# A change to a kernel

A Trainium2 kernel in raw Bass. Each change is traced through the code before it is run; then its result is given, and at the end why.

## The inputs

The reference program's inputs, by name, type and shape:

~~~text
x: float32 [8, 112, 256]
ctx_1024: float32 [8, 375, 256]
mask_Bx1xSxS2_ik1: int32 [8, 1, 112, 375]
L0_attn_Wa_w: float32 [256, 256]
L0_attn_Wa_b: float32 [256]
L0_attn_Wb_w: float32 [256, 256]
L0_attn_Wb_b: float32 [256]
L0_attn_Wo_w: float32 [256, 256]
L0_attn_Wo_b: float32 [256]
L0_attn_C_w: float32 [256, 256]
L0_attn_C_b: float32 [256]
L0_attn_ln_g: float32 [256]
L0_attn_ln_b: float32 [256]
L0_attn_f1_w: float32 [1024, 256]
L0_attn_f1_b: float32 [1024]
L0_attn_f2_w: float32 [256, 1024]
L0_attn_f2_b: float32 [256]
L0_attn_p_w: float32 [256, 256]
L0_attn_p_b: float32 [256]
L0_attn_head_weights: float32 [16]
L0_xattn_Wq: float32 [256, 256]
L0_xattn_bq: float32 [256]
L0_xattn_Wk: float32 [256, 256]
L0_xattn_bk: float32 [256]
L0_xattn_Wv: float32 [256, 256]
L0_xattn_bv: float32 [256]
L0_ffn_w_router: float32 [256, 8]
L0_ffn_w_gating: float32 [256, 8]
L0_ffn_w_gate: float32 [8, 256, 1024]
L0_ffn_w_up: float32 [8, 256, 1024]
L0_ffn_w_down: float32 [8, 1024, 256]
~~~

## The kernel

This version passes the check below. Parts that the changes do not touch are left out, as marked.

~~~python
import concourse.bass as bass
from concourse import mybir
from contextlib import ExitStack
F32 = mybir.dt.float32
F32R = mybir.dt.float32r
I32 = mybir.dt.int32
ALU = mybir.AluOpType
ACT = mybir.ActivationFunctionType
AX = mybir.AxisListType
B, S, D = 8, 112, 256
SK = 375
H, DH = 16, 16
P = 128
KB = D // P
T = B * S
HALF = T // 2
BH = B // 2
FF = 1024
NF = FF // P
E = 8
KT, NK = 125, 3
HH = H // KB
HG = 4
VW = DH + 1
RING = 4
LEAD = RING - 1
LN_EPS = 1e-5
MASKED = -1e30
W_A, W_B, W_O, W_C, W_P, W_Q, W_K, W_V = range(8)
C_A, C_B, C_Q, C_K, C_F1, C_F2 = 0, 2, 4, 6, 8, 16
R_C, R_O, R_HEAD, R_G, R_B, R_P, R_V = range(7)
GATE_SCALE = 10.0 / (1.0 + 1.4901161193847656e-08)
TB = (0, 0, 2, 4, 4, 6, 0, 2)
ZB = (6, 0)
def decoder_layer(nc, x, context, mask, square, ff1, ff2, columns, rows, router, gate, up, down, constants, out):
    ctx = ExitStack()
    with ctx:
        def sb(name, shape, dt=F32, to=ctx):
            return to.enter_context(nc.sbuf_tensor(name, shape, dt))
        def sem(name):
            return ctx.enter_context(nc.semaphore(name))
        xs = sb("xs", [S, B, D])
        xpb = sb("xpb", [S, B, D])
        consts = sb("consts", [P, P + HH])
        cols = sb("cols", [P, 18])
        rowv = sb("rowv", [KT, 7, D])
        wsq = sb("wsq", [P, 8, KB, D])
# ... lines 48 to 56 left out
        qhi = sb("qhi", [P, KB, T], F32R)
        qlo = sb("qlo", [P, KB, T], F32R)
        ident = consts[:, 0:P]
        headmask = consts[:, P:P + HH]
        cw_dram = nc.dram_tensor("cw_dram", (E, T), F32, kind="Internal").ap()
        bank = ctx.enter_context(nc.psum_tensor("bank", [P, 8, 512], F32))
        one = ctx.enter_context(ExitStack())
# ... lines 64 to 79 left out
        one.close()
        two = ctx.enter_context(ExitStack())
        cxt = sb("cxt", [P, 2, KB, SK], to=two)
        khi = sb("khi", [P, 2, KB, SK + 1], F32R, to=two)
        klo = sb("klo", [P, 2, KB, SK + 1], F32R, to=two)
        vs = sb("vs", [KT, 2, NK, H, VW], to=two)
        mask_in = sb("mask_in", [S, 2, SK], I32, to=two)
        mbias = sb("mbias", [S, 2, SK + 1], F32R, to=two)
        some = sb("some", [S, 2, 1], to=two)
        qbh = sb("qbh", [P, 2, KB, HH, S], F32R, to=two)
        qbl = sb("qbl", [P, 2, KB, HH, S], F32R, to=two)
        smax = sb("smax", [S, 2, H], to=two)
        scored = sb("scored", [S, 2, SK], to=two)
        diag = sb("diag", [S, KB, HH, S], F32R, to=two)
        irep = sb("irep", [S, HG, S], F32R, to=two)
        minus = sb("minus", [S, KT + 1], F32R, to=two)
        prob = sb("prob", [KT, KB, NK, HH * S], to=two)
        osum = sb("osum", [S, H], to=two)
        orec = sb("orec", [S, H], to=two)
# ... lines 99 to 135 left out
        p_done, x1_ready, q_done, q_float, q_ready = (
            sem("p_done"), sem("x1_ready"), sem("q_done"), sem("q_float"), sem("q_ready"))
        kv_done, khi_ready, kv_out, mb_ready, mb_some = (
            sem("kv_done"), sem("khi_ready"), sem("kv_out"), sem("mb_ready"), sem("mb_some"))
        qb_ready, s_done, max_ready, diag_ready = (
            sem("qb_ready"), sem("s_done"), sem("max_ready"), sem("diag_ready"))
        st_done, exp_done, pv_done, o_out, o_step = (
            sem("st_done"), sem("exp_done"), sem("pv_done"), sem("o_out"), sem("o_step"))
        att_consts = sem("att_consts")
# ... lines 145 to 147 left out
        w_hi, w_lo, g_done, u_done, silu_ready, h_float, hhi_ready, h_split = map(
            sem, ("w_hi", "w_lo", "g_done", "u_done", "silu_ready", "h_float", "hhi_ready", "h_split"))
        chunk_used, y_out, acc_done, fin_done, fin_out = map(
            sem, ("chunk_used", "y_out", "acc_done", "fin_done", "fin_out"))
        START = ((st_done, 1), (kv_out, 1), (max_ready, 2), (exp_done, 2), (pv_done, 2), (o_out, 1),
                 (diag_ready, 3), (chunk_used, RING), (silu_ready, 1), (h_float, 2), (h_split, 1),
                 (y_out, 1), (acc_done, 1))
        def started(s):
            return sum(n for other, n in START if other is s)
        def at(eng, s, count):
            eng.wait_ge(s, count + started(s))
        def at_all(eng, *counts):
            for s, n in counts:
                at(eng, s, n)
                eng.sem_inc(passed, 1)
        def begin(eng, *sems):
            for s in sems:
                eng.sem_inc(s, started(s))
        def half(b):
            return slice(b * HALF, (b + 1) * HALF)
        def seq(b):
            return slice(b * S, (b + 1) * S)
        def pair(n):
            return bank[:, n:n + 2, 0:HALF]
# ... lines 172 to 174 left out
        def raw_part(slot, what):
            if what < 2:
                return raw[:, slot, what * 4 * D:(what + 1) * 4 * D].rearrange("p (k f) -> p k f", k=KB)
            return raw[:, slot, 8 * D:12 * D].rearrange("p (n d) -> p n d", n=4)
        def raw_chunk(slot, n, what):
            if what < 2:
                return raw_part(slot, what)[:, :, n * P:(n + 1) * P]
            return raw_part(slot, 2)[:, n, :]
        def chunk(w, r, what):
            part = w[:, r, what * 2 * P:(what + 1) * 2 * P]
            return part.rearrange("p (k f) -> p k f", k=KB) if what < 2 else part
        block = ctx.enter_context(nc.Block())
        @block.sync
        def _(sp):
            xv = x.rearrange("s (n b) d -> n s b d", n=2)
            sp.dma_start(xs[:, 0:BH, :], xv[0]).then_inc(in_x[0], 16)
            sp.dma_start(consts[:, :], constants).then_inc(in_consts, 16)
            sp.dma_start(cols[:, :], columns).then_inc(in_consts, 16)
            sp.dma_start(xs[:, BH:B, :], xv[1]).then_inc(in_x[1], 16)
            sp.dma_start(wsq[:, W_A:W_B + 1, :, :], square[:, W_A:W_B + 1, :, :]).then_inc(in_ab, 16)
            sp.dma_start(wsq[:, W_O:W_C + 1, :, :], square[:, W_O:W_C + 1, :, :]).then_inc(in_oc, 16)
            sp.dma_start(rowv[:, :, :], rows.rearrange("r d -> (r d)").partition_broadcast(KT)
                         .rearrange("s (r d) -> s r d", r=7)).then_inc(in_rows, 16)
            sp.dma_start(raw[:, 0, 0:KB * FF], ff1.rearrange("p k f -> p (k f)")).then_inc(in_ff[0], 16)
            sp.dma_start(raw[:, 1, 0:NF * D], ff2.rearrange("p n d -> p (n d)")).then_inc(in_ff[1], 16)
            sp.dma_start(wsq[:, W_P:W_Q + 1, :, :], square[:, W_P:W_Q + 1, :, :]).then_inc(in_pq, 16)
            sp.dma_start(wsq[:, W_K:W_V + 1, :, :], square[:, W_K:W_V + 1, :, :]).then_inc(in_kv, 16)
            sp.dma_start(wrt[:, :, :], router).then_inc(in_router, 16)
            def load_experts(e, s):
                f = slice(s * FF // 2, (s + 1) * FF // 2)
                n = slice(s * NF // 2, (s + 1) * NF // 2)
                sp.dma_start(raw_part(s, 0), gate_v[e, :, :, f]).then_inc(in_w[s], 16)
                sp.dma_start(raw_part(s, 1), up_v[e, :, :, f]).then_inc(in_w[s], 16)
                sp.dma_start(raw_part(s, 2), down_v[e, :, n, :]).then_inc(in_w[s], 16)
            def load_batch(b, s):
                sp.dma_start(cxt[:, s, :, :], context[b]).then_inc(in_ctx[s], 16)
                sp.dma_start(mask_in[:, s, :], mask[b]).then_inc(in_mask[s], 16)
            sp.wait_ge(ffw_hi, 4)
            sp.wait_ge(ffw_lo, 4)
            load_experts(0, 0)
            load_experts(0, 1)
            sp.wait_ge(q_ready, 2)
            load_batch(0, 0)
            load_batch(1, 1)
            with sp.Fori(0, 3) as i:
                for s in range(2):
                    at_all(sp, (kv_done, 5 * (2 * i + s) + 5), (mb_ready, 2 * i + s + 1))
                    load_batch(2 * i + 2 + s, s)
            with sp.Fori(1, E) as e:
                for s in range(2):
                    at_all(sp, (w_hi, 8 * (e - 1) + 4 * s + 4), (w_lo, 8 * (e - 1) + 4 * s + 4))
                    load_experts(e, s)
            ov = out.rearrange("b s d -> s b d")
            for n in range(4):
                sp.wait_ge(fin_out, n + 1)
                sp.dma_start(ov[:, 2 * n:2 * n + 2, :], xs[:, 2 * n:2 * n + 2, :]).then_inc(out_done, 16)
            sp.wait_ge(out_done, 64)
        @block.gpsimd
        def _(pool):
            count = [0]
            def link(ins):
                count[0] += 1
                ins.then_inc(pool_step, 1)
                pool.wait_ge(pool_step, count[0])
            begin(pool, diag_ready, acc_done)
            link(pool.memset(nhalf[:, :], -0.5))
            def rsqrt(ln, h):
                pool.wait_ge(var_ready, 2 * ln + h + 1)
                bs = slice(h * BH, (h + 1) * BH)
                pool.tensor_tensor(rstd[:, ln, bs], var[:, ln, bs], nhalf[:, bs], ALU.pow).then_inc(rstd_ready, 1)
            rsqrt(0, 0)
            rsqrt(0, 1)
            for n, (hi, lo) in enumerate(((w1hi, w1lo), (w2hi, w2lo))):
                for c in range(2):
                    pool.wait_ge(ffw_hi, 2 * n + c + 1)
                    src = raw[:, n, c * FF:(c + 1) * FF]
                    pool.tensor_tensor(lo[:, c, :], src, hi[:, c, :].bitcast(F32), ALU.subtract).then_inc(ffw_lo, 1)
            for ln in (1, 2):
                rsqrt(ln, 0)
                rsqrt(ln, 1)
            def spread(b, s):
                for k in range(KB):
                    for dst, src in ((qbh, qhi), (qbl, qlo)):
                        q = src[:, k, bass.ds(b * S, S)].bitcast(F32).unsqueeze(1).to_broadcast([P, HH, S])
                        m = headmask.unsqueeze(2).to_broadcast([P, HH, S])
                        pool.tensor_tensor(dst[:, s, k, :, :], q, m, ALU.mult).then_inc(qb_ready, 1)
            def diagonals(b, s, first=False):
                for k in range(KB):
                    at(pool, max_ready, H * b + HH * (k + 1))
                    if not first:
                        at(pool, st_done, 6 * (b - 1) + 3 * (k + 1))
                    i = ident[0:S, 0:S].unsqueeze(1).to_broadcast([S, HH, S])
                    m = smax[:, s, k * HH:(k + 1) * HH].unsqueeze(2).to_broadcast([S, HH, S])
                    pool.tensor_tensor(diag[:, k, :, :], i, m, ALU.mult).then_inc(diag_ready, 1)
            pool.wait_ge(q_ready, 2)
            spread(0, 0)
            diagonals(0, 0, True)
            def attend(b, s):
                at(pool, st_done, 6 * b)
                spread(b + 1, 1 - s)
                diagonals(b + 1, 1 - s)
            with pool.Fori(0, 3) as i:
                for s in range(2):
                    attend(2 * i + s, s)
            attend(6, 0)
            def split_low(e, n):
                at(pool, w_hi, 8 * e + n + 1)
                for what in range(3):
                    ins = pool.tensor_tensor(chunk(wlo, n % RING, what), raw_chunk(n // 4, n % 4, what),
                                             chunk(whi, n % RING, what).bitcast(F32), ALU.subtract)
                ins.then_inc(w_lo, 1)
            def accumulate(e):
                for m in range(KB):
                    at(pool, y_out, KB * e + m + 1)
                    at(pool, acc_done, KB * e + m)
                    pool.tensor_tensor(acc[:, m, :], acc[:, m, :], yw[:, m, :], ALU.add).then_inc(acc_done, 1)
            for n in range(LEAD):
                split_low(0, n)
# ... lines 293 to 298 left out
            for n in range(LEAD):
                split_low(1, n)
            def expert(e, more):
                accumulate(e - 1)
                for n in range(LEAD, NF):
                    split_low(e, n)
                if more:
                    for n in range(LEAD):
                        split_low(e + 1, n)
# ... lines 308 to 310 left out
            accumulate(E - 1)
        @block.scalar
        def _(act):
            begin(act, exp_done, silu_ready)
            def turn_out(n, dst):
                act.wait_ge(turned, n + 1)
                act.activation(dst, pair(TB[n]), ACT.Copy).then_inc(turned_out, 1)
            turn_out(0, nT[:, :, half(0)])
            turn_out(1, nT[:, :, half(1)])
            act.wait_ge(in_consts, 32)
            for h in range(2):
                for m in range(KB):
                    act.wait_ge(ab_done, 4 * h + m + 1)
                    act.activation(aT[:, m, half(h)], bank[:, 2 + m, 0:HALF], ACT.Tanh,
                                   bias=cols[:, C_A + m:C_A + m + 1]).then_inc(a_ready, 1)
            for n, hi in enumerate((w1hi, w2hi)):
                act.wait_ge(in_ff[n], 16)
                for c in range(2):
                    act.activation(hi[:, c, :], raw[:, n, c * FF:(c + 1) * FF], ACT.Copy).then_inc(ffw_hi, 1)
            act.wait_ge(h_ready, 4)
            turn_out(2, uT[:, :, half(0)])
            turn_out(3, uT[:, :, half(1)])
            for n in range(NF):
# ... lines 334 to 336 left out
                act.activation(fT[:, n % 2, :].rearrange("p (h t) -> p h t", h=2), pair(2 * (n % 2)), ACT.Gelu,
                               bias=cols[:, C_F1 + n:C_F1 + n + 1]).then_inc(gelu_ready, 1)
            turn_out(4, nT[:, :, half(0)])
            turn_out(5, nT[:, :, half(1)])
            def key_high(b, s, k):
                act.wait_ge(kv_done, 5 * b + k + 1)
                act.activation(khi[:, s, k, 0:SK], bank[:, 7, 0:SK], ACT.Identity,
                               bias=cols[:, C_K + k:C_K + k + 1]).then_inc(khi_ready, 1)
            def exps(b, u):
                k, t = u // NK, u % NK
                at(act, st_done, 6 * b + u + 1)
                at(act, pv_done, 2 * b + k - 1)
                act.activation(prob[:, k, t, :].rearrange("p (g t) -> p g t", g=2),
                               bank[0:KT, 2 + 2 * (u % 2):4 + 2 * (u % 2), 0:HG * S], ACT.Exp).then_inc(exp_done, 1)
            act.wait_ge(q_ready, 2)
            key_high(0, 0, 0)
            key_high(0, 0, 1)
            def attend(b, s, more):
                for u in range(6):
                    exps(b, u)
                    if more and u < 2:
                        key_high(b + 1, 1 - s, u)
            with act.Fori(0, 3) as i:
                for s in range(2):
                    attend(2 * i + s, s, True)
            attend(6, 0, True)
# ... lines 363 to 376 left out
            for j, scale in enumerate((1.0, GATE_SCALE)):
                act.activation(lg[:, :, j, :], lg[:, :, j, :], ACT.Exp, scale=scale).then_inc(soft_exp, 1)
            act.wait_ge(cwT_done, 1)
            act.activation(cwT[:, :].rearrange("e (h t) -> e h t", h=2), bank[0:E, 5:7, 0:HALF], ACT.Copy)\
# ... lines 381 to 386 left out
            def silu(e, n):
                f = 8 * e + n
                act.wait_ge(g_done, f + 1)
                at(act, h_float, f - 1)
                act.activation(sg[:, n % 2, :].rearrange("p (h t) -> p h t", h=2), pair(0), ACT.Silu)\
                   .then_inc(silu_ready, 1)
            def expert(e, more):
                for n in range(NF):
                    silu(e, n)
                    if n < NF - LEAD:
                        split_high(e, n + LEAD)
                    elif more:
                        split_high(e + 1, n + LEAD - NF)
# ... lines 400 to 403 left out
        def _(dve):
            count = [0]
            def did(ins):
                count[0] += 1
                ins.then_inc(dve_step, 1)
            def sync():
                dve.wait_ge(dve_step, count[0])
# ... lines 411 to 421 left out
            def normalize(ln, h, src, dst):
                dve.wait_ge(rstd_ready, 2 * ln + h + 1)
                for b in range(h * BH, (h + 1) * BH):
                    did(dve.tensor_scalar(dst[:, b, :], src[:, b, :], mv[:, ln, b, 0:1], rstd[:, ln, b:b + 1],
                                          ALU.subtract, ALU.mult))
                sync()
# ... lines 428 to 452 left out
                def over(r):
                    return rowv[0:S, r, :].unsqueeze(1).to_broadcast([S, BH, D])
# ... lines 455 to 475 left out
            for n in range(NF):
# ... lines 477 to 481 left out
                dve.tensor_tensor(flo[:, n % 2, :], fT[:, n % 2, :], fhi[:, n % 2, :].bitcast(F32),
                                  ALU.subtract).then_inc(f_split, 1)
            dve.wait_ge(f2_done, NF)
            for m in range(KB):
                dve.scalar_tensor_tensor(hT[:, m, :].rearrange("p (h t) -> p h t", h=2), pair(4 + 2 * m),
                                         cols[:, C_F2 + m:C_F2 + m + 1],
                                         uT[:, m, :].rearrange("p (h t) -> p h t", h=2),
                                         ALU.add, ALU.add).then_inc(v_ready, 1)
            for h in range(2):
                for n in range(2):
# ... lines 492 to 499 left out
            for h in range(2):
                for m in range(KB):
                    dve.wait_ge(q_done, 2 * h + m + 1)
                    dve.tensor_scalar(qf[:, m, half(h)], bank[:, 2 * h + m, 0:HALF], cols[:, C_Q + m:C_Q + m + 1],
                                      float(DH) ** -0.5, ALU.add, ALU.mult).then_inc(q_float, 1)
                dve.wait_ge(q_float, 2 * h + 2)
                did(dve.tensor_copy(qhi[:, :, half(h)], qf[:, :, half(h)]))
                sync()
                dve.tensor_tensor(qlo[:, :, half(h)], qf[:, :, half(h)], qhi[:, :, half(h)].bitcast(F32),
                                  ALU.subtract).then_inc(q_ready, 1)
            dve.wait_ge(q_ready, 2)
            dve.tensor_copy(irep[:, :, :], ident[0:S, 0:S].unsqueeze(1).to_broadcast([S, HG, S])).then_inc(att_consts, 1)
            dve.memset(orec[:, :], -1.0).then_inc(att_consts, 1)
            dve.wait_ge(att_consts, 2)
            dve.tensor_copy(minus[:, :], orec[:, 0:1].to_broadcast([S, KT + 1])).then_inc(att_consts, 1)
            dve.memset(vs[:, :, :, :, DH:VW], 1.0).then_inc(att_consts, 1)
            dve.memset(khi[:, :, :, SK:SK + 1].bitcast(F32), 0.0).then_inc(att_consts, 1)
            def key_low(b, s, k):
                dve.wait_ge(khi_ready, KB * b + k + 1)
                dve.scalar_tensor_tensor(klo[:, s, k, 0:SK], bank[:, 7, 0:SK], cols[:, C_K + k:C_K + k + 1],
                                         khi[:, s, k, 0:SK].bitcast(F32), ALU.add, ALU.subtract).then_inc(kv_out, 1)
            def values(b, s, t):
                dve.wait_ge(kv_done, 5 * b + KB + t + 1)
                dve.tensor_tensor(vs[:, s, t, :, 0:DH], bank[0:KT, 7, 0:D].rearrange("t (h d) -> t h d", h=H),
                                  rowv[:, R_V, :].rearrange("t (h d) -> t h d", h=H), ALU.add).then_inc(kv_out, 1)
            def mask_bias(b, s, loads, first=False):
                dve.wait_ge(in_mask[s], loads)
                if not first:
                    at(dve, st_done, 6 * (b - 1))
                dve.tensor_scalar(mbias[:, s, 0:SK], mask_in[:, s, :], 0.0, MASKED, ALU.is_equal, ALU.mult)\
                   .then_inc(mb_ready, 1)
                dve.wait_ge(mb_ready, b + 1)
                dve.tensor_reduce(some[:, s, :], mbias[:, s, 0:SK].bitcast(F32), AX.X, ALU.max).then_inc(mb_some, 1)
                dve.wait_ge(mb_some, 2 * b + 1)
                dve.tensor_scalar(some[:, s, :], some[:, s, :], -1.0, None, ALU.is_ge).then_inc(mb_some, 1)
            def row_max(b, s, h):
                at_all(dve, (s_done, H * b + h + 1), (max_ready, H * b + h - 1),
                       *([(diag_ready, 2 * b - 2)] if h == 0 else []))
                dve.tensor_tensor_reduce(out=scored[:, h % 2, :], in0=bank[0:S, h % 2, 0:SK],
                                         in1=mbias[:, s, 0:SK].bitcast(F32), scale=1.0, scalar=3 * MASKED,
                                         op0=ALU.add, op1=ALU.max, accum_out=smax[:, s, h:h + 1])\
                   .then_inc(max_ready, 1)
            def output(b, s):
                at(dve, pv_done, 2 * b + 2)
                o = bank[0:S, 6, 0:H * VW].rearrange("s (h v) -> s h v", h=H)
                dve.reciprocal(orec[:, :], o[:, :, DH]).then_inc(o_step, 1)
                dve.wait_ge(o_step, 3 * b + 1)
                dve.tensor_scalar(osum[:, :], orec[:, :], some[:, s, :], None, ALU.mult).then_inc(o_step, 1)
                dve.wait_ge(o_step, 3 * b + 2)
                dve.tensor_tensor(att[:, :, :], o[:, :, 0:DH], osum[:, :].unsqueeze(2).to_broadcast([S, H, DH]),
                                  ALU.mult).then_inc(o_step, 1)
                dve.wait_ge(o_step, 3 * b + 3)
                xb = xs[:, bass.ds(b, 1), :].rearrange("s o d -> s (o d)")
                dve.tensor_tensor(xb, xb, att[:, :, :].rearrange("s h d -> s (h d)"), ALU.add).then_inc(o_out, 1)
            key_low(0, 0, 0)
            key_low(0, 0, 1)
            for t in range(NK):
                values(0, 0, t)
            mask_bias(0, 0, 16, True)
            for h in range(H):
                row_max(0, 0, h)
            def attend(b, s, before, more, loads):
                if more:
                    key_low(b + 1, 1 - s, 0)
                    key_low(b + 1, 1 - s, 1)
                if before:
                    output(b - 1, 1 - s)
                if more:
                    mask_bias(b + 1, 1 - s, loads)
                    values(b + 1, 1 - s, 0)
                    for h in range(H):
                        if h == 5:
                            values(b + 1, 1 - s, 1)
                        if h == 10:
                            values(b + 1, 1 - s, 2)
                        row_max(b + 1, 1 - s, h)
            attend(0, 0, False, True, 16)
            with dve.Fori(0, 3) as i:
                for s in (1, 0):
# ... lines 579 to 587 left out
            for h in range(2):
# ... lines 589 to 591 left out
                dve.tensor_tensor(x3lo[:, :, half(h)], x3T[:, :, half(h)], x3hi[:, :, half(h)].bitcast(F32),
                                  ALU.subtract).then_inc(x3_split, 1)
            dve.wait_ge(lg_done, 1)
            logits = bank[0:S, 4, 0:B * 2 * E].rearrange("s (b j e) -> s b j e", b=B, j=2)
            did(dve.tensor_reduce(lmax[:, :, :], logits, AX.X, ALU.max))
            sync()
            dve.tensor_tensor(lg[:, :, :, :].rearrange("s b j e -> s (b j) e"), logits.rearrange("s b j e -> s (b j) e"),
                              lmax[:, :, :].rearrange("s b j -> s (b j)").unsqueeze(2).to_broadcast([S, 2 * B, E]),
                              ALU.subtract).then_inc(lg_ready, 1)
            dve.wait_ge(soft_exp, 2)
            did(dve.tensor_reduce(lsum[:, :, :], lg[:, :, :, :], AX.X, ALU.add))
# ... lines 603 to 620 left out
            def hidden(e, n):
# ... lines 622 to 631 left out
                dve.tensor_tensor(hlo[:, n % 2, :], hid[:, :], hhi[:, n % 2, :].bitcast(F32),
                                  ALU.subtract).then_inc(h_split, 1)
            def weigh(e, first=False):
                at(dve, chunk_used, 8 * e + 8)
                for m in range(KB):
                    if not first:
                        at(dve, acc_done, KB * (e - 1) + m + 1)
                    dve.tensor_tensor(yw[:, m, :].rearrange("p (h t) -> p h t", h=2), pair(4 + 2 * m),
                                      cwb[:, bass.ds(e, 1), :].rearrange("p o (h t) -> p (o h) t", h=2),
                                      ALU.mult).then_inc(y_out, 1)
            for n in range(NF):
                hidden(0, n)
# ... lines 644 to 649 left out
            for n in range(4):
                dve.wait_ge(fin_done, n + 1)
                dve.tensor_tensor(xs[:, 2 * n:2 * n + 2, :], bank[0:S, n, :].rearrange("s (b d) -> s b d", b=2),
                                  xs[:, 2 * n:2 * n + 2, :], ALU.add).then_inc(fin_out, 1)
        @block.tensor
        def _(pe):
            begin(pe, st_done, pv_done, chunk_used)
            mm = pe.matmul
            def turn(n, src, h):
                for k in range(KB):
                    for b in range(BH):
                        ins = pe.transpose(bank[:, TB[n] + k, b * S:(b + 1) * S],
                                           src[:, h * BH + b, k * P:(k + 1) * P], ident[0:S, 0:S])
                ins.then_inc(turned, 1)
# ... lines 664 to 741 left out
                        ins = mm(bank[:, 2 * h + m, 0:HALF], wsq[:, W_Q, k, m * P:(m + 1) * P], nT[:, k, half(h)],
                                 start=k == 0, stop=k == KB - 1)
                    ins.then_inc(q_done, 1)
            def key_value(b, s, g, loads=None):
                if loads is not None:
                    pe.wait_ge(in_ctx[s], loads)
                at(pe, kv_out, 5 * b + g)
                for k in range(KB):
                    c = cxt[:, s, k, :]
                    if g < KB:
                        ins = mm(bank[:, 7, 0:SK], wsq[:, W_K, k, g * P:(g + 1) * P], c,
                                 start=k == 0, stop=k == KB - 1)
                    else:
                        t = g - KB
                        ins = mm(bank[0:KT, 7, 0:D], c[:, t * KT:(t + 1) * KT], wsq[:, W_V, k, :],
                                 start=k == 0, stop=k == KB - 1)
                ins.then_inc(kv_done, 1)
            def score(b, s, h):
                if h == 0:
                    at(pe, kv_out, 5 * b + 2)
                    pe.wait_ge(qb_ready, 4 * b + 4)
                at(pe, max_ready, H * b + h - 1)
                k, j = h // HH, h % HH
                mm(bank[0:S, h % 2, 0:SK + 1], qbh[:, s, k, j, :], khi[:, s, k, :], start=True, stop=True)\
                    .then_inc(s_done, 1)
            def scores_t(b, s, u):
                k, t = u // NK, u % NK
                at(pe, exp_done, 6 * b + u - 1)
                if t == 0:
                    at(pe, diag_ready, 2 * b + k + 1)
                ks = slice(t * KT, (t + 1) * KT)
                for g in range(2):
                    o = bank[0:KT, 2 + 2 * (u % 2) + g, 0:HG * S]
                    qh = qbh[:, s, k, g * HG:(g + 1) * HG, :].rearrange("p h t -> p (h t)")
                    ql = qbl[:, s, k, g * HG:(g + 1) * HG, :].rearrange("p h t -> p (h t)")
                    dg = diag[:, k, g * HG:(g + 1) * HG, :].rearrange("p h t -> p (h t)")
                    mm(o, khi[:, s, k, ks], qh, start=True, stop=False)
                    mm(o, khi[:, s, k, ks], ql, start=False, stop=False)
                    mm(o, klo[:, s, k, ks], qh, start=False, stop=False)
                    mm(o, mbias[:, s, ks], irep[:, :, :].rearrange("p h t -> p (h t)"), start=False, stop=False)
                    ins = mm(o, minus[:, 0:KT], dg, start=False, stop=True)
                ins.then_inc(st_done, 1)
            def weighted(b, s, k, heads):
                if heads[0] == 0:
                    at(pe, exp_done, 6 * b + 3 * k + 3)
                    if k == 0:
                        at(pe, o_out, b)
                        at(pe, kv_out, 5 * b + 5)
                for j in heads:
                    h = k * HH + j
                    for t in range(NK):
                        ins = mm(bank[0:S, 6, h * VW:(h + 1) * VW], prob[:, k, t, j * S:(j + 1) * S],
                                 vs[:, s, t, h, :], start=t == 0, stop=t == NK - 1)
                if heads[-1] == HH - 1:
                    ins.then_inc(pv_done, 1)
            pe.wait_ge(in_kv, 16)
            pe.wait_ge(q_ready, 2)
            for g in range(5):
                key_value(0, 0, g, 16 if g == 0 else None)
            pe.wait_ge(att_consts, 5)
            pe.wait_ge(mb_ready, 1)
            for h in range(H):
                score(0, 0, h)
            def attend(b, s, before, more, loads):
                for u in range(6):
                    scores_t(b, s, u)
                    if u < 2 and before:
                        weighted(b - 1, 1 - s, 1, range(4 * u, 4 * u + 4))
                    if u >= 3:
                        weighted(b, s, 0, ((0, 1, 2), (3, 4, 5), (6, 7))[u - 3])
                    if more and u < 5:
                        key_value(b + 1, 1 - s, u, loads if u == 0 else None)
                    if more and u >= 3:
                        for h in ((0, 1, 2, 3, 4), (5, 6, 7, 8, 9), (10, 11, 12, 13, 14, 15))[u - 3]:
                            score(b + 1, 1 - s, h)
            attend(0, 0, False, True, 16)
            with pe.Fori(0, 3) as i:
                for s in (1, 0):
# ... lines 820 to 882 left out
def kernel(**inputs):
# ... lines 884 to 886 left out
    def get(name):
        return np.asarray(inputs[name])
    def block1(name):
        return get("L0_attn_" + name)
    def in_blocks(w):
        return w.reshape(-1, P, w.shape[1]).transpose(1, 0, 2)
# ... lines 893 to 896 left out
        block1("Wa_b"), block1("Wb_b"), get("L0_xattn_bq"), get("L0_xattn_bk"), block1("f1_b"), block1("f2_b"))], axis=1)
    rows = np.stack([block1("C_b"), block1("Wo_b"), np.repeat(block1("head_weights"), DH), block1("ln_g"),
                     block1("ln_b"), block1("p_b"), get("L0_xattn_bv")])
    heads = (np.arange(P)[:, None] // DH == np.arange(HH)[None, :])
    arrays = {
        "x": get("x").transpose(1, 0, 2),
        "context": get("ctx_1024").transpose(0, 2, 1).reshape(B, KB, P, SK).transpose(0, 2, 1, 3),
# ... lines 904 to 910 left out
        "gate": get("L0_ffn_w_gate"),
        "up": get("L0_ffn_w_up"),
        "down": get("L0_ffn_w_down"),
        "constants": np.concatenate([np.eye(P), heads], axis=1).astype(np.float32),
    }
    arrays = {n: np.ascontiguousarray(a) for n, a in arrays.items()}
    nc = bacc.Bacc("TRN2", target_bir_lowering=False, num_devices=1)
    args = [nc.dram_tensor(n, a.shape, mybir.dt.from_np(a.dtype), kind="ExternalInput").ap() for n, a in arrays.items()]
    y = nc.dram_tensor("y", (B, S, D), F32, kind="ExternalOutput").ap()
# ... lines 920 to 923 left out
~~~

## The check

Each version is built for the chip and then run in the instruction-level simulator with its race detector on. The run must end, and the outputs must be finite and agree with the reference within bounds. A version can fail by a data race, a semaphore race, a deadlock, NaN or inf, wrong values, a read of memory that it has not written, or a refusal by the build. The simulator fills memory that was never written with NaN and refuses most reads of bytes that still belong to an earlier tile.

## Change 1, to the kernel above

~~~diff
--- before.py
+++ after.py
@@ -21,6 +21,9 @@
 KT, NK = 125, 3
 HH = H // KB
 HG = 4
+NG = H // HG
+GP = HG * DH
+MR = S + HH
 VW = DH + 1
 RING = 4
 LEAD = RING - 1
@@ -31,6 +34,7 @@
 R_C, R_O, R_HEAD, R_G, R_B, R_P, R_V = range(7)
 GATE_SCALE = 10.0 / (1.0 + 1.4901161193847656e-08)
 TB = (0, 0, 2, 4, 4, 6, 0, 2)
+HEADS_AT = ((), (0, 1, 2), (3, 4, 5), (6, 7, 8), (9, 10, 11), (12, 13, 14, 15))
 ZB = (6, 0)
 def decoder_layer(nc, x, context, mask, square, ff1, ff2, columns, rows, router, gate, up, down, constants, out):
     ctx = ExitStack()
@@ -41,7 +45,7 @@
             return ctx.enter_context(nc.semaphore(name))
         xs = sb("xs", [S, B, D])
         xpb = sb("xpb", [S, B, D])
-        consts = sb("consts", [P, P + HH])
+        consts = sb("consts", [P, P + HG + HH])
         cols = sb("cols", [P, 18])
         rowv = sb("rowv", [KT, 7, D])
         wsq = sb("wsq", [P, 8, KB, D])
@@ -57,7 +61,8 @@
         qhi = sb("qhi", [P, KB, T], F32R)
         qlo = sb("qlo", [P, KB, T], F32R)
         ident = consts[:, 0:P]
-        headmask = consts[:, P:P + HH]
+        headmask = consts[:, P:P + HG]
+        rowmask = consts[:, P + HG:P + HG + HH]
         cw_dram = nc.dram_tensor("cw_dram", (E, T), F32, kind="Internal").ap()
         bank = ctx.enter_context(nc.psum_tensor("bank", [P, 8, 512], F32))
         one = ctx.enter_context(ExitStack())
@@ -80,19 +85,18 @@
         one.close()
         two = ctx.enter_context(ExitStack())
         cxt = sb("cxt", [P, 2, KB, SK], to=two)
-        khi = sb("khi", [P, 2, KB, SK + 1], F32R, to=two)
-        klo = sb("klo", [P, 2, KB, SK + 1], F32R, to=two)
+        keys = sb("keys", [P, 2, NG, SK + 1], F32R, to=two)
+        qboth = sb("qboth", [P, 2, NG, S], to=two)
+        qbh = sb("qbh", [P, 2, NG, HG, S], F32R, to=two)
+        qbl = sb("qbl", [P, 2, NG, HG, S], F32R, to=two)
         vs = sb("vs", [KT, 2, NK, H, VW], to=two)
         mask_in = sb("mask_in", [S, 2, SK], I32, to=two)
-        mbias = sb("mbias", [S, 2, SK + 1], F32R, to=two)
+        mbias = sb("mbias", [MR, 2, SK + 1], F32R, to=two)
         some = sb("some", [S, 2, 1], to=two)
-        qbh = sb("qbh", [P, 2, KB, HH, S], F32R, to=two)
-        qbl = sb("qbl", [P, 2, KB, HH, S], F32R, to=two)
-        smax = sb("smax", [S, 2, H], to=two)
+        smax = sb("smax", [S, KB, MR], to=two)
         scored = sb("scored", [S, 2, SK], to=two)
-        diag = sb("diag", [S, KB, HH, S], F32R, to=two)
-        irep = sb("irep", [S, HG, S], F32R, to=two)
-        minus = sb("minus", [S, KT + 1], F32R, to=two)
+        smaxT = sb("smaxT", [MR, KB, S], to=two)
+        weighed = sb("weighed", [MR, KB, HH, S], F32R, to=two)
         prob = sb("prob", [KT, KB, NK, HH * S], to=two)
         osum = sb("osum", [S, H], to=two)
         orec = sb("orec", [S, H], to=two)
@@ -137,8 +141,9 @@
             sem("p_done"), sem("x1_ready"), sem("q_done"), sem("q_float"), sem("q_ready"))
         kv_done, khi_ready, kv_out, mb_ready, mb_some = (
             sem("kv_done"), sem("khi_ready"), sem("kv_out"), sem("mb_ready"), sem("mb_some"))
-        qb_ready, s_done, max_ready, diag_ready = (
-            sem("qb_ready"), sem("s_done"), sem("max_ready"), sem("diag_ready"))
+        qboth_ready, qb_ready, s_done, max_ready = (
+            sem("qboth_ready"), sem("qb_ready"), sem("s_done"), sem("max_ready"))
+        maxT_done, maxT_out, weighed_ready = sem("maxT_done"), sem("maxT_out"), sem("weighed_ready")
         st_done, exp_done, pv_done, o_out, o_step = (
             sem("st_done"), sem("exp_done"), sem("pv_done"), sem("o_out"), sem("o_step"))
         att_consts = sem("att_consts")
@@ -150,7 +155,7 @@
         chunk_used, y_out, acc_done, fin_done, fin_out = map(
             sem, ("chunk_used", "y_out", "acc_done", "fin_done", "fin_out"))
         START = ((st_done, 1), (kv_out, 1), (max_ready, 2), (exp_done, 2), (pv_done, 2), (o_out, 1),
-                 (diag_ready, 3), (chunk_used, RING), (silu_ready, 1), (h_float, 2), (h_split, 1),
+                 (qb_ready, 1), (maxT_done, 1), (maxT_out, 2), (weighed_ready, 2), (chunk_used, RING), (silu_ready, 1), (h_float, 2), (h_split, 1),
                  (y_out, 1), (acc_done, 1))
         def started(s):
             return sum(n for other, n in START if other is s)
@@ -236,7 +241,7 @@
                 count[0] += 1
                 ins.then_inc(pool_step, 1)
                 pool.wait_ge(pool_step, count[0])
-            begin(pool, diag_ready, acc_done)
+            begin(pool, qb_ready, weighed_ready, acc_done)
             link(pool.memset(nhalf[:, :], -0.5))
             def rsqrt(ln, h):
                 pool.wait_ge(var_ready, 2 * ln + h + 1)
@@ -253,26 +258,26 @@
                 rsqrt(ln, 0)
                 rsqrt(ln, 1)
             def spread(b, s):
+                pool.wait_ge(qboth_ready, b + 1)
+                for part, dst in enumerate((qbh, qbl)):
+                    for g in range(NG):
+                        q = qboth[:, part, g, :].unsqueeze(1).to_broadcast([P, HG, S])
+                        m = headmask.unsqueeze(2).to_broadcast([P, HG, S])
+                        pool.tensor_tensor(dst[:, s, g, :, :], q, m, ALU.mult).then_inc(qb_ready, 1)
+            def weigh_rows(b, first=False):
                 for k in range(KB):
-                    for dst, src in ((qbh, qhi), (qbl, qlo)):
-                        q = src[:, k, bass.ds(b * S, S)].bitcast(F32).unsqueeze(1).to_broadcast([P, HH, S])
-                        m = headmask.unsqueeze(2).to_broadcast([P, HH, S])
-                        pool.tensor_tensor(dst[:, s, k, :, :], q, m, ALU.mult).then_inc(qb_ready, 1)
-            def diagonals(b, s, first=False):
-                for k in range(KB):
-                    at(pool, max_ready, H * b + HH * (k + 1))
+                    at(pool, maxT_out, 2 * b + k + 1)
                     if not first:
                         at(pool, st_done, 6 * (b - 1) + 3 * (k + 1))
-                    i = ident[0:S, 0:S].unsqueeze(1).to_broadcast([S, HH, S])
-                    m = smax[:, s, k * HH:(k + 1) * HH].unsqueeze(2).to_broadcast([S, HH, S])
-                    pool.tensor_tensor(diag[:, k, :, :], i, m, ALU.mult).then_inc(diag_ready, 1)
-            pool.wait_ge(q_ready, 2)
+                    i = smaxT[:, k, :].unsqueeze(1).to_broadcast([MR, HH, S])
+                    m = rowmask[0:MR, :].unsqueeze(2).to_broadcast([MR, HH, S])
+                    pool.tensor_tensor(weighed[:, k, :, :], i, m, ALU.mult).then_inc(weighed_ready, 1)
             spread(0, 0)
-            diagonals(0, 0, True)
+            weigh_rows(0, True)
             def attend(b, s):
                 at(pool, st_done, 6 * b)
                 spread(b + 1, 1 - s)
-                diagonals(b + 1, 1 - s)
+                weigh_rows(b + 1)
             with pool.Fori(0, 3) as i:
                 for s in range(2):
                     attend(2 * i + s, s)
@@ -311,7 +316,7 @@
             accumulate(E - 1)
         @block.scalar
         def _(act):
-            begin(act, exp_done, silu_ready)
+            begin(act, exp_done, maxT_out, silu_ready)
             def turn_out(n, dst):
                 act.wait_ge(turned, n + 1)
                 act.activation(dst, pair(TB[n]), ACT.Copy).then_inc(turned_out, 1)
@@ -338,10 +343,27 @@
                                bias=cols[:, C_F1 + n:C_F1 + n + 1]).then_inc(gelu_ready, 1)
             turn_out(4, nT[:, :, half(0)])
             turn_out(5, nT[:, :, half(1)])
+            def both(b):
+                at(act, qb_ready, 2 * NG * b)
+                bs = bass.ds(b * S, S)
+                for part, src in enumerate((qhi, qlo)):
+                    for rows in (slice(0, GP), slice(GP, P)):
+                        for i in range(2):
+                            own = slice(i * GP, (i + 1) * GP)
+                            ins = act.activation(qboth[rows, part, i:NG:2, :], src[own, :, bs].bitcast(F32), ACT.Copy)
+                ins.then_inc(qboth_ready, 1)
             def key_high(b, s, k):
                 act.wait_ge(kv_done, 5 * b + k + 1)
-                act.activation(khi[:, s, k, 0:SK], bank[:, 7, 0:SK], ACT.Identity,
-                               bias=cols[:, C_K + k:C_K + k + 1]).then_inc(khi_ready, 1)
+                for i in range(2):
+                    own = slice(i * GP, (i + 1) * GP)
+                    ins = act.activation(keys[own, s, 2 * k + i, 0:SK], bank[own, 7, 0:SK], ACT.Identity,
+                                         bias=cols[own, C_K + k:C_K + k + 1])
+                ins.then_inc(khi_ready, 1)
+            def max_out(b, k):
+                at(act, maxT_done, 2 * b + k + 1)
+                at(act, weighed_ready, 2 * b + k - 1)
+                act.activation(smaxT[:, k, :], bank[0:MR, 6, H * VW + k * S:H * VW + (k + 1) * S], ACT.Copy)\
+                   .then_inc(maxT_out, 1)
             def exps(b, u):
                 k, t = u // NK, u % NK
                 at(act, st_done, 6 * b + u + 1)
@@ -349,13 +371,21 @@
                 act.activation(prob[:, k, t, :].rearrange("p (g t) -> p g t", g=2),
                                bank[0:KT, 2 + 2 * (u % 2):4 + 2 * (u % 2), 0:HG * S], ACT.Exp).then_inc(exp_done, 1)
             act.wait_ge(q_ready, 2)
+            both(0)
             key_high(0, 0, 0)
             key_high(0, 0, 1)
+            max_out(0, 0)
             def attend(b, s, more):
+                if more:
+                    both(b + 1)
                 for u in range(6):
                     exps(b, u)
+                    if u == 0:
+                        max_out(b, 1)
                     if more and u < 2:
                         key_high(b + 1, 1 - s, u)
+                    if more and u == 4:
+                        max_out(b + 1, 0)
             with act.Fori(0, 3) as i:
                 for s in range(2):
                     attend(2 * i + s, s, True)
@@ -508,16 +538,19 @@
                 dve.tensor_tensor(qlo[:, :, half(h)], qf[:, :, half(h)], qhi[:, :, half(h)].bitcast(F32),
                                   ALU.subtract).then_inc(q_ready, 1)
             dve.wait_ge(q_ready, 2)
-            dve.tensor_copy(irep[:, :, :], ident[0:S, 0:S].unsqueeze(1).to_broadcast([S, HG, S])).then_inc(att_consts, 1)
-            dve.memset(orec[:, :], -1.0).then_inc(att_consts, 1)
-            dve.wait_ge(att_consts, 2)
-            dve.tensor_copy(minus[:, :], orec[:, 0:1].to_broadcast([S, KT + 1])).then_inc(att_consts, 1)
+            dve.tensor_copy(smax[:, :, 0:S], ident[0:S, 0:S].unsqueeze(1).to_broadcast([S, KB, S]))\
+               .then_inc(att_consts, 1)
+            dve.memset(mbias[96:MR, :, :].bitcast(F32), -1.0).then_inc(att_consts, 1)
             dve.memset(vs[:, :, :, :, DH:VW], 1.0).then_inc(att_consts, 1)
-            dve.memset(khi[:, :, :, SK:SK + 1].bitcast(F32), 0.0).then_inc(att_consts, 1)
+            dve.memset(keys[:, :, :, SK:SK + 1].bitcast(F32), 0.0).then_inc(att_consts, 1)
             def key_low(b, s, k):
                 dve.wait_ge(khi_ready, KB * b + k + 1)
-                dve.scalar_tensor_tensor(klo[:, s, k, 0:SK], bank[:, 7, 0:SK], cols[:, C_K + k:C_K + k + 1],
-                                         khi[:, s, k, 0:SK].bitcast(F32), ALU.add, ALU.subtract).then_inc(kv_out, 1)
+                for i in range(2):
+                    own, other = slice(i * GP, (i + 1) * GP), slice((1 - i) * GP, (2 - i) * GP)
+                    ins = dve.scalar_tensor_tensor(
+                        keys[other, s, 2 * k + i, 0:SK], bank[own, 7, 0:SK], cols[own, C_K + k:C_K + k + 1],
+                        keys[own, s, 2 * k + i, 0:SK].bitcast(F32), ALU.add, ALU.subtract)
+                ins.then_inc(kv_out, 1)
             def values(b, s, t):
                 dve.wait_ge(kv_done, 5 * b + KB + t + 1)
                 dve.tensor_tensor(vs[:, s, t, :, 0:DH], bank[0:KT, 7, 0:D].rearrange("t (h d) -> t h d", h=H),
@@ -526,18 +559,19 @@
                 dve.wait_ge(in_mask[s], loads)
                 if not first:
                     at(dve, st_done, 6 * (b - 1))
-                dve.tensor_scalar(mbias[:, s, 0:SK], mask_in[:, s, :], 0.0, MASKED, ALU.is_equal, ALU.mult)\
+                dve.tensor_scalar(mbias[0:S, s, 0:SK], mask_in[:, s, :], 0.0, MASKED, ALU.is_equal, ALU.mult)\
                    .then_inc(mb_ready, 1)
                 dve.wait_ge(mb_ready, b + 1)
-                dve.tensor_reduce(some[:, s, :], mbias[:, s, 0:SK].bitcast(F32), AX.X, ALU.max).then_inc(mb_some, 1)
+                dve.tensor_reduce(some[:, s, :], mbias[0:S, s, 0:SK].bitcast(F32), AX.X, ALU.max).then_inc(mb_some, 1)
                 dve.wait_ge(mb_some, 2 * b + 1)
                 dve.tensor_scalar(some[:, s, :], some[:, s, :], -1.0, None, ALU.is_ge).then_inc(mb_some, 1)
             def row_max(b, s, h):
                 at_all(dve, (s_done, H * b + h + 1), (max_ready, H * b + h - 1),
-                       *([(diag_ready, 2 * b - 2)] if h == 0 else []))
+                       *([(maxT_done, 2 * b)] if h == 0 else []))
                 dve.tensor_tensor_reduce(out=scored[:, h % 2, :], in0=bank[0:S, h % 2, 0:SK],
-                                         in1=mbias[:, s, 0:SK].bitcast(F32), scale=1.0, scalar=3 * MASKED,
-                                         op0=ALU.add, op1=ALU.max, accum_out=smax[:, s, h:h + 1])\
+                                         in1=mbias[0:S, s, 0:SK].bitcast(F32), scale=1.0, scalar=3 * MASKED,
+                                         op0=ALU.add, op1=ALU.max,
+                                         accum_out=smax[:, h // HH, S + h % HH:S + h % HH + 1])\
                    .then_inc(max_ready, 1)
             def output(b, s):
                 at(dve, pv_done, 2 * b + 2)
@@ -555,24 +589,25 @@
             key_low(0, 0, 1)
             for t in range(NK):
                 values(0, 0, t)
+            dve.wait_ge(att_consts, 4)
             mask_bias(0, 0, 16, True)
             for h in range(H):
                 row_max(0, 0, h)
             def attend(b, s, before, more, loads):
                 if more:
+                    mask_bias(b + 1, 1 - s, loads)
                     key_low(b + 1, 1 - s, 0)
-                    key_low(b + 1, 1 - s, 1)
-                if before:
+                    for h in range(H):
+                        row_max(b + 1, 1 - s, h)
+                        if h == HEADS_AT[1][-1]:
+                            key_low(b + 1, 1 - s, 1)
+                            if before:
+                                output(b - 1, 1 - s)
+                        for t in range(NK):
+                            if h == HEADS_AT[2 + t][-1]:
+                                values(b + 1, 1 - s, t)
+                elif before:
                     output(b - 1, 1 - s)
-                if more:
-                    mask_bias(b + 1, 1 - s, loads)
-                    values(b + 1, 1 - s, 0)
-                    for h in range(H):
-                        if h == 5:
-                            values(b + 1, 1 - s, 1)
-                        if h == 10:
-                            values(b + 1, 1 - s, 2)
-                        row_max(b + 1, 1 - s, h)
             attend(0, 0, False, True, 16)
             with dve.Fori(0, 3) as i:
                 for s in (1, 0):
@@ -653,7 +688,7 @@
                                   xs[:, 2 * n:2 * n + 2, :], ALU.add).then_inc(fin_out, 1)
         @block.tensor
         def _(pe):
-            begin(pe, st_done, pv_done, chunk_used)
+            begin(pe, st_done, pv_done, maxT_done, chunk_used)
             mm = pe.matmul
             def turn(n, src, h):
                 for k in range(KB):
@@ -757,29 +792,34 @@
                                  start=k == 0, stop=k == KB - 1)
                 ins.then_inc(kv_done, 1)
             def score(b, s, h):
-                if h == 0:
-                    at(pe, kv_out, 5 * b + 2)
-                    pe.wait_ge(qb_ready, 4 * b + 4)
+                if h % HH == 0:
+                    at(pe, kv_out, 5 * b + 1 + h // HH)
+                if h % HG == 0:
+                    at(pe, qb_ready, 2 * NG * b + h // HG + 1)
                 at(pe, max_ready, H * b + h - 1)
-                k, j = h // HH, h % HH
-                mm(bank[0:S, h % 2, 0:SK + 1], qbh[:, s, k, j, :], khi[:, s, k, :], start=True, stop=True)\
+                g, j = h // HG, h % HG
+                mm(bank[0:S, h % 2, 0:SK + 1], qbh[:, s, g, j, :], keys[:, s, g, :], start=True, stop=True)\
                     .then_inc(s_done, 1)
+            def turn_max(b, k):
+                at(pe, max_ready, H * b + HH * (k + 1))
+                at(pe, maxT_out, 2 * b + k - 1)
+                pe.transpose(bank[0:MR, 6, H * VW + k * S:H * VW + (k + 1) * S], smax[:, k, :], ident[0:S, 0:S])\
+                  .then_inc(maxT_done, 1)
             def scores_t(b, s, u):
                 k, t = u // NK, u % NK
                 at(pe, exp_done, 6 * b + u - 1)
                 if t == 0:
-                    at(pe, diag_ready, 2 * b + k + 1)
+                    at(pe, weighed_ready, 2 * b + k + 1)
+                if u == 0:
+                    at(pe, qb_ready, 2 * NG * (b + 1))
                 ks = slice(t * KT, (t + 1) * KT)
-                for g in range(2):
-                    o = bank[0:KT, 2 + 2 * (u % 2) + g, 0:HG * S]
-                    qh = qbh[:, s, k, g * HG:(g + 1) * HG, :].rearrange("p h t -> p (h t)")
-                    ql = qbl[:, s, k, g * HG:(g + 1) * HG, :].rearrange("p h t -> p (h t)")
-                    dg = diag[:, k, g * HG:(g + 1) * HG, :].rearrange("p h t -> p (h t)")
-                    mm(o, khi[:, s, k, ks], qh, start=True, stop=False)
-                    mm(o, khi[:, s, k, ks], ql, start=False, stop=False)
-                    mm(o, klo[:, s, k, ks], qh, start=False, stop=False)
-                    mm(o, mbias[:, s, ks], irep[:, :, :].rearrange("p h t -> p (h t)"), start=False, stop=False)
-                    ins = mm(o, minus[:, 0:KT], dg, start=False, stop=True)
+                for i in range(2):
+                    o = bank[0:KT, 2 + 2 * (u % 2) + i, 0:HG * S]
+                    g = 2 * k + i
+                    mm(o, keys[:, s, g, ks], qbh[:, s, g, :, :].rearrange("p h t -> p (h t)"), start=True, stop=False)
+                    mm(o, keys[:, s, g, ks], qbl[:, s, g, :, :].rearrange("p h t -> p (h t)"), start=False, stop=False)
+                    ins = mm(o, mbias[:, s, ks],
+                             weighed[:, k, i * HG:(i + 1) * HG, :].rearrange("p h t -> p (h t)"), start=False, stop=True)
                 ins.then_inc(st_done, 1)
             def weighted(b, s, k, heads):
                 if heads[0] == 0:
@@ -798,22 +838,27 @@
             pe.wait_ge(q_ready, 2)
             for g in range(5):
                 key_value(0, 0, g, 16 if g == 0 else None)
-            pe.wait_ge(att_consts, 5)
+            pe.wait_ge(att_consts, 4)
             pe.wait_ge(mb_ready, 1)
             for h in range(H):
                 score(0, 0, h)
+            turn_max(0, 0)
             def attend(b, s, before, more, loads):
                 for u in range(6):
                     scores_t(b, s, u)
+                    if u == 0:
+                        turn_max(b, 1)
+                    if more:
+                        for h in HEADS_AT[u]:
+                            score(b + 1, 1 - s, h)
                     if u < 2 and before:
                         weighted(b - 1, 1 - s, 1, range(4 * u, 4 * u + 4))
                     if u >= 3:
                         weighted(b, s, 0, ((0, 1, 2), (3, 4, 5), (6, 7))[u - 3])
                     if more and u < 5:
                         key_value(b + 1, 1 - s, u, loads if u == 0 else None)
-                    if more and u >= 3:
-                        for h in ((0, 1, 2, 3, 4), (5, 6, 7, 8, 9), (10, 11, 12, 13, 14, 15))[u - 3]:
-                            score(b + 1, 1 - s, h)
+                    if more and u == 4:
+                        turn_max(b + 1, 0)
             attend(0, 0, False, True, 16)
             with pe.Fori(0, 3) as i:
                 for s in (1, 0):
@@ -897,7 +942,8 @@
         block1("Wa_b"), block1("Wb_b"), get("L0_xattn_bq"), get("L0_xattn_bk"), block1("f1_b"), block1("f2_b"))], axis=1)
     rows = np.stack([block1("C_b"), block1("Wo_b"), np.repeat(block1("head_weights"), DH), block1("ln_g"),
                      block1("ln_b"), block1("p_b"), get("L0_xattn_bv")])
-    heads = (np.arange(P)[:, None] // DH == np.arange(HH)[None, :])
+    heads = np.arange(P)[:, None] // DH % HG == np.arange(HG)[None, :]
+    maxima = (np.arange(P)[:, None] < S) | (np.arange(P)[:, None] - S == np.arange(HH)[None, :])
     arrays = {
         "x": get("x").transpose(1, 0, 2),
         "context": get("ctx_1024").transpose(0, 2, 1).reshape(B, KB, P, SK).transpose(0, 2, 1, 3),
@@ -911,7 +957,7 @@
         "gate": get("L0_ffn_w_gate"),
         "up": get("L0_ffn_w_up"),
         "down": get("L0_ffn_w_down"),
-        "constants": np.concatenate([np.eye(P), heads], axis=1).astype(np.float32),
+        "constants": np.concatenate([np.eye(P), heads, maxima], axis=1).astype(np.float32),
     }
     arrays = {n: np.ascontiguousarray(a) for n, a in arrays.items()}
     nc = bacc.Bacc("TRN2", target_bir_lowering=False, num_devices=1)
~~~

### Trace

1. The hunks in order.
- Constants: `NG` = 4, `GP` = 64, `MR` = 120, `HEADS_AT`.
- `consts` widens to 140 columns: `headmask` 128:132, `rowmask` 132:140.
- SBUF: `keys`, `qboth`, `smaxT`, `weighed` added; `khi`, `klo`, `diag`, `irep`, `minus` removed; `mbias` has 120 partitions; `smax` is `[S, KB, MR]`, no slot index.
- Semaphores `qboth_ready`, `maxT_done`, `maxT_out`, `weighed_ready`; starts: `qb_ready` 1, `maxT_done` 1, `maxT_out` 2, `weighed_ready` 2.
- Pool: `spread` reads `qboth`; `weigh_rows` replaces `diagonals`.
- ACT: `both`, two-part `key_high` (bank 7), `max_out` (bank 6).
- DVE: four memset/copy constants, two-part `key_low`, `row_max` waits on `maxT_done`, `attend` reordered.
- PE: `score` waits, `turn_max` into bank 6, three matmuls in `scores_t`, `attend` reordered.
- Host: `heads`, `maxima`.

2. Does `turn_max` fit bank 6? `H * VW` = 272; k=0 covers columns 272:384, k=1 covers 384:496, below 512, on partitions 0:120. `weighted` writes `bank[0:S, 6, h * VW:(h + 1) * VW]`, columns 0:272. The bytes are disjoint, bank and quadrants are shared. The Trainium skill, page "PSUM — Partial Sum Buffer", states that two different engines on one bank and quadrant at once collide even on disjoint columns, reads included. In the attention code bank 6 now has four users: PE `weighted`, PE `turn_max`, ACT `max_out`, DVE `output`.

3. Written-bits. Each head in `weighted` opens with `start=t == 0` and closes after three matmuls inside one call. `turn_max` is issued between calls, so no open group has its bits cleared.

4. Can the prologue end? PE: `key_value` g waits `kv_out` ≥ g+1; start 1, then DVE `key_low` 0, 1 and `values` 0..2 raise it to 6. ACT runs `both(0)` (`qb_ready` ≥ 1, met by the start), then `key_high`. Pool `spread(0, 0)` raises `qb_ready` to 9; `score` h=12 needs 0+3+1+1 = 5. `row_max(0, 0, 0)` needs `maxT_done` ≥ 1, the start. `turn_max(0, 0)` needs `max_ready` ≥ 10 and `maxT_out` ≥ 1; `max_out(0, 0)` needs `maxT_done` ≥ 2 and `weighed_ready` ≥ 1; `weigh_rows` k=0 needs `maxT_out` ≥ 3. Every count is reachable.

5. Can trip b=0 end? `scores_t(0, 0, 0)` needs `weighed_ready` ≥ 3 and `qb_ready` ≥ 9. `turn_max(0, 1)` needs `max_ready` ≥ 18. ACT: `both(1)`, `exps(0, 0)`, `max_out(0, 1)`; pool finishes k=1, then `spread(1, 1)` after `qboth_ready` ≥ 2. PE u=1 `score(1, 1, 0)` needs `kv_out` ≥ 7, given by `key_low(1, 1, 0)`, which follows `key_high(1, 1, 0)` and `key_value(1, 1, 0)` at u=0. `key_value` g=2 needs `key_low(1, 1, 1)`, placed after h=2; g=3 needs `values` 0 after h=5; g=4 needs `values` 1 after h=8. Head 8 (u=3) needs `kv_out` ≥ 5+2+1 = 8, met by `key_low(1, 1, 1)`. `row_max(1, 1, 0)` needs `maxT_done` ≥ 3, which is `turn_max(0, 1)`, so both halves of `smax` are read before being overwritten. The chain advances; a middle trip repeats it with b shifted.

6. Is `max_out(0, 0)` apart from PE writes to bank 6? The next PE write is `turn_max(0, 1)`, behind `scores_t(0, 0, 0)`, which waits `weighed_ready` 2b+1, set after `maxT_out` 2b+1. Closed by that chain. In trip b, `max_out(b + 1, 0)` follows `turn_max(b + 1, 0)`, last at u=4; PE then issues `scores_t(b, s, 5)`, heads 12..15 of `score`, and `weighted(b, s, 0, (6, 7))`. `scores_t` u=5 waits for `exps(b, 3)` only, before `max_out` on ACT. `score` waits on `max_ready`; `row_max` h=12 to 14 wait on `s_done` and `max_ready`, none on `maxT_out`. `weighted` waits only when `heads[0] == 0`. So for b=0, ACT's read of bank 6, columns 272:384, and PE's writes to columns 102:136 of the same bank have no semaphore between them. This is met first in trip b=0, u=4 to 5.

7. Is `max_out(b, 1)` apart from PE? For b=1, u=0, PE issues `turn_max(1, 1)`, no scores since `HEADS_AT[0]` is empty, then at once `weighted(0, 0, 1, range(0, 4))`. Its one wait is `exp_done` 6·0+3+3 = 6, `exps(0, 5)`, long done. ACT's `max_out(1, 1)` waits `maxT_done` 2b+2 and `weighed_ready` 2b, and starts as the transpose completes, while PE runs twelve matmuls into columns 136:204 of bank 6, partitions 0:112. The overlap is both unordered and close in time, and it recurs for b=1..7.

8. DVE `output(b - 1)` against `turn_max`. It waits `pv_done` 2b, set at u=1 of trip b, after `turn_max(b, 1)`. `turn_max(b + 1, 0)` follows `weighted(b, s, 0, (0, 1, 2))`, which waits `o_out` b. Against `max_out(b, 1)`: `output` follows `key_low(b + 1, ., 1)`, behind `key_high(b + 1, ., 1)`, issued after `max_out(b, 1)` on ACT. On the last trip `elif before: output(b - 1, 1 - s)` has no `key_low` ahead of it; its caller is left out.

9. First writers. `smax[:, :, 0:S]` by the copy, columns 112:120 by `row_max`. `mbias[96:MR]` by the memset, rows 96:112 overwritten by `mask_bias` after `dve.wait_ge(att_consts, 4)`; four increments remain, matching PE's wait of 4. `keys` gets the high part on `own` and the low part on `other`, column 375 by memset. `qboth` is covered by 2×2×2 copies. `both(0)` follows `act.wait_ge(q_ready, 2)`, which replaces pool's removed wait.

10. Increments on the last instruction only. `both`, `key_high` and `key_low` signal on `ins`, the last of several on one engine. Earlier writes of the group are covered only if completion on ACT and DVE follows the FIFO order; this stays a secondary doubt. `qboth` reuse is closed by `at(act, qb_ready, 2 * NG * b)`.

11. Arithmetic. Group g holds channels (g%2)·64 of block g//2; `qboth` repeats them on both halves, `headmask` uses p//16 % 4, so each matmul sums q·(khi+klo). `weighed` rows below 112 are the identity, row 112+j holds head j's maximum, met by −1 rows of `mbias`. The softmax is preserved.

12. Legality. `key_low` has inputs starting at one partition (0 or 64) and an output on the other half; its SBUF inputs share a start. `both` shifts 64 partitions on ACT; whether the build accepts that, the Trainium skill does not say. The memset starts at partition 96. SBUF use falls: `khi`+`klo` equal `keys`, `qbh` keeps its size, `qboth` adds 3584 bytes, `irep` frees 1792; net growth is small.

13. Weighing. No deadlock appears and the values are right by construction. The bank 6 accesses of steps 6 and 7 lack any ordering on every schedule: ACT `max_out` reads while PE `weighted` writes the same bank and quadrants. First is `max_out(1, 0)` against `weighted(0, 0, 0, (6, 7))`, then `max_out(1, 1)` against `weighted(0, 0, 1, range(0, 4))`. A refusal over the partition shifts is possible but unsupported by the printed lines. The forecast is a PSUM bank conflict reported as a data race.

Verdict before the run: it fails with a data race (chance of passing: 14 in 100).

### Result

The version failed with a data race.

~~~text
PsumBankConflict: PSUM bank conflict (core 0): PE WRITE(bank) and the earlier Activation READ(bank) both use PSUM bank 6, partitions 0-31, and nothing orders them: the earlier instruction is Activation instruction #54 and engine PE is only synchronized with Activation instructions through #52.
Prior Instruction I-639 : ACT Activation wait:S[weighed_ready]>=R[Activation_tmp_636] out=[dt.float32@smaxT_set:[[224, 120], [1, 112]]] in=[dt.float32@bank_set+3344:[[4096, 120], [1, 112]], 0, 1, 0] func=ActivationFunctionType.Copy  update:S[maxT_out]++1
Current Instruction I-2629 :  PE Matmult out=[dt.float32@bank_set+3174:[[4096, 112], [1, 17]]] in=[dt.float32@vs_set+102:[[1632, 125], [1, 17]], dt.float32@prob_set+672:[[5376, 125], [1, 112]]] start_tensor_calc=True stop_tensor_calc=False tile_size=(128, 128) tile_position=(0, 0) 
~~~

## Trying a fix

Step 6: offset 3174 is head 6 of `weighted`, 3344 is `max_out`'s k=0 read. PE needs `maxT_out` waits there and at step 7's place. Separately, the reordered `mask_bias(b + 1)` overwrites `some` before `output(b - 1)` reads that slot; that update must follow `output`.

~~~diff
--- before.py
+++ after.py
@@ -563,4 +563,5 @@
                    .then_inc(mb_ready, 1)
                 dve.wait_ge(mb_ready, b + 1)
+            def mask_some(b, s):
                 dve.tensor_reduce(some[:, s, :], mbias[0:S, s, 0:SK].bitcast(F32), AX.X, ALU.max).then_inc(mb_some, 1)
                 dve.wait_ge(mb_some, 2 * b + 1)
@@ -592,4 +593,5 @@
             dve.wait_ge(att_consts, 4)
             mask_bias(0, 0, 16, True)
+            mask_some(0, 0)
             for h in range(H):
                 row_max(0, 0, h)
@@ -604,4 +606,5 @@
                             if before:
                                 output(b - 1, 1 - s)
+                            mask_some(b + 1, 1 - s)
                         for t in range(NK):
                             if h == HEADS_AT[2 + t][-1]:
@@ -853,6 +856,10 @@
                             score(b + 1, 1 - s, h)
                     if u < 2 and before:
+                        if u == 0:
+                            at(pe, maxT_out, 2 * b + 2)
                         weighted(b - 1, 1 - s, 1, range(4 * u, 4 * u + 4))
                     if u >= 3:
+                        if more and u == 5:
+                            at(pe, maxT_out, 2 * b + 3)
                         weighted(b, s, 0, ((0, 1, 2), (3, 4, 5), (6, 7))[u - 3])
                     if more and u < 5:
~~~

Both counts, 2b+2 and 2b+3, come from `max_out` calls whose ACT predecessors need only PE work already issued, so no cycle arises. The first wait also orders `max_out(b, 1)` before `output(b - 1)` through `pv_done`. `mask_some` keeps the `mb_some` order, and later `max_ready` waits cover its result. Left-out calls and a further fault behind the first remain the risk; a pass is likelier than not. Chance of passing: 82 in 100.

The patched version passed the check.

The pass confirms that the version patched with all four hunks runs clean in the simulator (it was not run on a chip). It cures the fault, but PE now gives up running `weighted` beside `max_out` at those two places. Neither of the two waits, nor the move of `mask_some`, was tested alone. The try's "must follow `output`" holds for two slots of `some`; a third slot would serve too. Its "need only PE work already issued" leaves out Pool: `both(b + 1)` also waits for `qb_ready` from `spread(b)`, which needs no later PE work.

## Why change 1 failed

The Trainium skill, page "PSUM — Partial Sum Buffer", gives the rule: accesses by two engines to one bank and quadrant that overlap in time raise `PSUM_COLLISION` and corrupt reads, even on disjoint columns. A chip is therefore exposed too. Before the change only `weighted` and `output` used bank 6 in the printed attention code, ordered by `pv_done` and `o_out`.

The trace in hindsight. Step 6 decided it, naming the reported pair.

Step 7's second conflict was not reported; the patched version orders it as well. Its "b=1..7" rests partly on left-out callers. Its "starts as the transpose completes" is unsupported: on ACT `exps(b, 0)` stands before `max_out(b, 1)`. The pair is unordered, but how close in time the two come was not shown. The same wait settles step 8's doubt: `max_out(b, 1)` now comes before `output(b - 1)` through `pv_done`, where `before` holds.

Step 12 is false in "SBUF use falls": use grows by 3584 + 896 + 832 + 16 − 1792 − 504 = 3032 bytes per partition. The build accepted its partition shifts.

Step 13's "the values are right by construction" is false for the failing version: the reordered `attend` lets `mask_bias(b + 1, 1 - s, loads)` replace `some` before `output(b - 1, 1 - s)` multiplies by it. The result is wrong for a row that is fully masked in only one of the two batches. No run showed this.

The last-instruction increments of step 10 remain in the patched version, so the pass settles them for the simulator only.

To carry over. When a change puts a new result into spare columns of a PSUM bank already in use, list every other engine's access to that bank and quadrant, and find a semaphore chain for each pair. Check especially the matmul calls that skip their waits, because disjoint columns give no protection.
